# Attention phase: score block widths of a chunk's first row, SP queue order, output-projection units at slot H, and the last piece's exchange and low-part split

A Trainium2 kernel in raw Bass, reviewed for correctness before it was run.

## The reference

~~~python
import numpy as np
import jax
import jax.numpy as jnp
def _softmax(x, axis=-1):
    return jax.nn.softmax(x, axis=axis)
def _gelu(x):
    return jax.nn.gelu(x, approximate=True)
def _silu(x):
    return jax.nn.silu(x)
def _sigmoid(x):
    return jax.nn.sigmoid(x)
def _layernorm(x, axis=-1, eps=1e-05):
    m = jnp.mean(x, axis=axis, keepdims=True)
    v = jnp.var(x, axis=axis, keepdims=True)
    return (x - m) / jnp.sqrt(v + eps)
def _scatter_add(tgt, idx, src, axis=0):
    return tgt.at[idx].add(src)
def _segment_sum(src, seg, n):
    return jax.ops.segment_sum(src, seg, n)
kernel_name = 'mk_prb_d1_jaxref_r4_5a2ba7'
def setup_inputs(seed: int=0):
    np.random.seed(seed)
    _w = jnp.asarray
    def _L0_attn_setup():
        import jax, jax.numpy as jnp
        import numpy as np
        DIM = 512
        N_HEADS = 16
        KV_RANK = 128
        NOPE = 128
        ROPE = 64
        VDIM = 128
        QK_HEAD = NOPE + ROPE
        THETA = 10000.0
        EPS = 1e-06
        SCALE = QK_HEAD ** (-0.5)
        NEG_INF = -1e+30
        def precompute_freqs(seq_len, head_dim, theta=THETA):
            freqs = 1.0 / theta ** (np.arange(0, head_dim, 2, dtype=np.float32) / head_dim)
            ang = np.outer(np.arange(seq_len, dtype=np.float32), freqs)
            return (jnp.asarray(np.cos(ang)), jnp.asarray(np.sin(ang)))
        def apply_rope(x, cos, sin):
            x2 = x.reshape(*x.shape[:-1], -1, 2)
            x0, x1 = (x2[..., 0], x2[..., 1])
            c = cos[None, :, None, :]
            s = sin[None, :, None, :]
            r0 = x0 * c - x1 * s
            r1 = x0 * s + x1 * c
            return jnp.stack([r0, r1], axis=-1).reshape(x.shape)
        def rmsnorm(x, w, eps=EPS):
            rms = jnp.sqrt(jnp.mean(x * x, axis=-1, keepdims=True) + eps)
            return x / rms * w
        key = jax.random.key(seed)
        ks = jax.random.split(key, 5)
        B, S = (2, 512)
        sc = lambda n: 1.0 / np.sqrt(n)
        return {'x': jax.random.normal(ks[0], (B, S, DIM), jnp.float32), 'wq': jax.random.normal(ks[1], (N_HEADS * QK_HEAD, DIM), jnp.float32) * sc(DIM), 'wkv_a': jax.random.normal(ks[2], (KV_RANK + ROPE, DIM), jnp.float32) * sc(DIM), 'wkv_b': jax.random.normal(ks[3], (N_HEADS * (NOPE + VDIM), KV_RANK), jnp.float32) * sc(KV_RANK), 'wo': jax.random.normal(ks[4], (DIM, N_HEADS * VDIM), jnp.float32) * sc(N_HEADS * VDIM), 'kv_norm_w': jnp.ones((KV_RANK,), jnp.float32)}
    _L0_attn_in = _L0_attn_setup()
    def _L0_ffn_setup():
        import jax, jax.numpy as jnp
        import numpy as np
        B, S, D_IN, D_OUT = (4, 512, 512, 512)
        EPS = 1e-10
        key = jax.random.key(seed)
        kx, kw, kb = jax.random.split(key, 3)
        x = jax.random.normal(kx, (B, S, D_IN), dtype=jnp.float32)
        weight = jax.random.normal(kw, (D_OUT, D_IN), dtype=jnp.float32) * 0.02
        bias = jax.random.normal(kb, (D_OUT,), dtype=jnp.float32) * 0.02
        return {'x': x, 'weight': weight, 'bias': bias}
    _L0_ffn_in = _L0_ffn_setup()
    _d = {'L0_attn_x': _L0_attn_in['x'], 'L0_attn_wq': _L0_attn_in['wq'], 'L0_attn_wkv_a': _L0_attn_in['wkv_a'], 'L0_attn_wkv_b': _L0_attn_in['wkv_b'], 'L0_attn_wo': _L0_attn_in['wo'], 'L0_attn_kv_norm_w': _L0_attn_in['kv_norm_w'], 'L0_ffn_weight': _L0_ffn_in['weight'], 'L0_ffn_bias': _L0_ffn_in['bias']}
    _x0 = _d['L0_attn_x']
    _d['L0_attn_x'] = jax.random.normal(jax.random.fold_in(jax.random.key(seed), 1), (1, 2048, 512), dtype=_x0.dtype)
    del _x0
    return _d
def reference(L0_attn_x, L0_attn_wq, L0_attn_wkv_a, L0_attn_wkv_b, L0_attn_wo, L0_attn_kv_norm_w, L0_ffn_weight, L0_ffn_bias):
    def _L0_attn_ref(x, wq, wkv_a, wkv_b, wo, kv_norm_w):
        import jax, jax.numpy as jnp
        import numpy as np
        DIM = 512
        N_HEADS = 16
        KV_RANK = 128
        NOPE = 128
        ROPE = 64
        VDIM = 128
        QK_HEAD = NOPE + ROPE
        THETA = 10000.0
        EPS = 1e-06
        SCALE = QK_HEAD ** (-0.5)
        NEG_INF = -1e+30
        def precompute_freqs(seq_len, head_dim, theta=THETA):
            freqs = 1.0 / theta ** (np.arange(0, head_dim, 2, dtype=np.float32) / head_dim)
            ang = np.outer(np.arange(seq_len, dtype=np.float32), freqs)
            return (jnp.asarray(np.cos(ang)), jnp.asarray(np.sin(ang)))
        def apply_rope(x, cos, sin):
            x2 = x.reshape(*x.shape[:-1], -1, 2)
            x0, x1 = (x2[..., 0], x2[..., 1])
            c = cos[None, :, None, :]
            s = sin[None, :, None, :]
            r0 = x0 * c - x1 * s
            r1 = x0 * s + x1 * c
            return jnp.stack([r0, r1], axis=-1).reshape(x.shape)
        def rmsnorm(x, w, eps=EPS):
            rms = jnp.sqrt(jnp.mean(x * x, axis=-1, keepdims=True) + eps)
            return x / rms * w
        B, S, _ = x.shape
        cos, sin = precompute_freqs(S, ROPE)
        q = (x @ wq.T).reshape(B, S, N_HEADS, QK_HEAD)
        q_nope, q_pe = (q[..., :NOPE], q[..., NOPE:])
        q_pe = apply_rope(q_pe, cos, sin)
        kv = x @ wkv_a.T
        kv_lat, k_pe = (kv[..., :KV_RANK], kv[..., KV_RANK:])
        k_pe = apply_rope(k_pe[:, :, None, :], cos, sin)[:, :, 0, :]
        wkv_b_h = wkv_b.reshape(N_HEADS, NOPE + VDIM, KV_RANK)
        q_lat = jnp.einsum('bshd,hdc->bshc', q_nope, wkv_b_h[:, :NOPE])
        kv_cache = rmsnorm(kv_lat, kv_norm_w)
        scores = (jnp.einsum('bshc,btc->bsht', q_lat, kv_cache) + jnp.einsum('bshr,btr->bsht', q_pe, k_pe)) * SCALE
        causal = jnp.tril(jnp.ones((S, S), bool))
        scores = jnp.where(causal[None, :, None, :], scores, NEG_INF)
        attn = jax.nn.softmax(scores, axis=-1)
        out_lat = jnp.einsum('bsht,btc->bshc', attn, kv_cache)
        out = jnp.einsum('bshc,hdc->bshd', out_lat, wkv_b_h[:, NOPE:])
        return out.reshape(B, S, N_HEADS * VDIM) @ wo.T
    def _L0_ffn_ref(x, weight, bias):
        import jax, jax.numpy as jnp
        import numpy as np
        B, S, D_IN, D_OUT = (4, 512, 512, 512)
        EPS = 1e-10
        scale = jnp.mean(jnp.abs(weight))
        w_t = jnp.clip(jnp.round(weight / (scale + EPS)), -1.0, 1.0)
        w_ste = weight + jax.lax.stop_gradient(w_t * scale - weight)
        return jnp.einsum('bsi,oi->bso', x, w_ste) + bias
    x = L0_attn_x
    xn = _layernorm(x, axis=-1)
    x = x + _L0_attn_ref(xn, L0_attn_wq, L0_attn_wkv_a, L0_attn_wkv_b, L0_attn_wo, L0_attn_kv_norm_w) + _L0_ffn_ref(xn, L0_ffn_weight, L0_ffn_bias)
    return x
_drawn_inputs = setup_inputs
def setup_inputs(seed=0):
    import zlib
    import numpy as np
    out = dict(_drawn_inputs(seed))
    spreads = {'L0_attn_kv_norm_w': (1.0, 0.2)}
    factors = {'L0_ffn_bias': 3.017}
    for name, (base, spread) in spreads.items():
        noise = np.random.default_rng([zlib.crc32(name.encode()), seed]).standard_normal(out[name].shape)
        drawn = base * np.exp(spread * noise) if base else spread * noise
        out[name] = jnp.asarray(drawn.astype(out[name].dtype))
    for name, factor in factors.items():
        out[name] = (out[name] * factor).astype(out[name].dtype)
    return out
~~~

## The kernel before

This version passed the check below.

Parts that the change does not touch are left out, as marked.

~~~python
from contextlib import ExitStack
import numpy as np
import concourse.bass as bass
from concourse import mybir
ALU = mybir.AluOpType
ACT = mybir.ActivationFunctionType
AXX = mybir.AxisListType.X
F32 = mybir.dt.float32
F32R = mybir.dt.float32r
BF16 = mybir.dt.bfloat16
ENG = mybir.EngineType
P = 128
S = 2048
D = 512
H = 16
NOPE = 128
ROPE = 64
HALF = ROPE // 2
RANK = 128
VDIM = 128
QK = NOPE + ROPE
IT = D // P
CW = 512
NCH = S // CW
QB = CW // P
NT = S // P
SCALE = float(QK) ** -0.5
MASKED = -1.0e30
LN_EPS = 1e-5
RMS_EPS = 1e-6
FFN_EPS = 1e-10
LOWEST = -3.0e38
SCORE_RING = 3
ROW_RING = 3
HIGH_RING = 3
GROUP = 1024
HEADS = NCH * H
SLOTS = 2 * H + 4 * H
CHANGES = (H + 2, 2 * H + 3, 4 * H + 3)
def need(eng, sem, value):
    if value > 0:
        eng.wait_ge(sem, value)
def chunk_of(g):
    return g // H
def tiles_of(g):
    return QB * (chunk_of(g) + 1)
def tiles_before(g):
    j = chunk_of(g)
    return QB * H * (j * (j + 1) // 2) + QB * (j + 1) * (g - H * j)
def opens_chunk(g):
    return g % H == 0
def head_of(s):
    return s if s < 2 * H else H + s // 2
def piece_of(g, i):
    return g if g < 2 * H else 2 * (g - H) + i // 2
def last_piece(g):
    return piece_of(g, QB - 1)
def rows_of(s):
    return QB if s < 2 * H else QB // 2
def first_row(s):
    return 0 if s < 2 * H else 2 * (s % 2)
def opens_head(s):
    return s < SLOTS and first_row(s) == 0
def closes_head(s):
    return first_row(s) + rows_of(s) == QB
def piece_tiles(s):
    return QB * chunk_of(head_of(s)) + first_row(s) + rows_of(s)
def group_tiles(s, k):
    wide = GROUP // (P * rows_of(s))
    return wide * k, min(wide * (k + 1), piece_tiles(s))
def groups_of(s):
    return -(-piece_tiles(s) * rows_of(s) * P // GROUP)
def groups_before(s):
    return sum(groups_of(i) for i in range(s))
def phase(s):
# ... lines 76 to 82 left out
def split_place(s):
    last = value_unit(s + 2, groups_of(s) - 1)
    return (s + 2, last + 1) if last + 1 < units_of(s + 2) else (s + 3, 0)
def high_place(s, k):
    if k < HIGH_RING:
        if phase(s + 1) == 3 and k == 0:
# ... lines 89 to 93 left out
        return (s - 3,) if s >= 3 else ()
    if s < 2 * H:
        return s - 3, s - 2
    if s == 2 * H:
        return (2 * H - 3,)
    if s == 2 * H + 1:
        return (2 * H - 2,)
    return (s // 2 + H - 2,) if s % 2 == 0 and s > 2 * H else ()
def out_unit(s, g, i):
    if s < H:
        return (1, 1, 2, 3)[i]
    if s == H and g == s - 3:
        return i // 2
    if s <= 2 * H:
        return (None, None, 0, 1)[i] if g == s - 3 else (6, 7, None, None)[i]
    return 0 if s % 2 else (2 + i if phase(s) == 2 else (1, 2, 4, 5)[i])
def latent_unit(s, it):
    if s < 2 * H:
        return (1 + it // 2, 2 + it)[phase(s)]
    return it if s < SLOTS and closes_head(s) else None
def query_unit(s):
    if s < 2 * H:
        return (2, 6)[phase(s)]
    return 4 if s < SLOTS and closes_head(s) else None
def rotary_unit(s):
    return (1 if s == H - 1 else 0, 1 if s == 2 * H - 1 else 0, 3 if s == 4 * H - 2 else 2, 1)[phase(s)] if opens_head(s) else None
def rotate_ops(s, u):
    if not opens_head(s):
        return ()
    if phase(s) == 0:
# ... lines 124 to 140 left out
RAW = 2 * D + 2 * RANK
EARLY = 4
LATE = H - EARLY
BLOCKS = NT
PREP_STEPS = BLOCKS + 4
WEIGHT_STEPS = {1: 0, 2: 1, 5: 2, 6: 3, 9: 4, 10: 5, 13: 6, 14: 7}
PAIR_STEPS = {1: 0, 3: 1, 5: 2, 7: 3, 9: 4, 11: 5, 12: 6, 13: 7}
PAIRS = H // 2
QUERY_SEMAPHORES = ("wq_in", "rot_projected", "rot_read", "rot_added", "lat_projected", "q_high", "q_split", "qp_high", "qp_ready")
# ... lines 150 to 163 left out
def load_raw(eng, t, keep, stored, g):
    eng.dma_start(raw_of(keep, g), t["raw"][g]).then_inc(stored["raw"][g % ROW_RING], 16)
def build_prepare(nc, t, keep, stored):
    with ExitStack() as ctx:
        def sb(name, shape, dt=F32):
            return ctx.enter_context(nc.sbuf_tensor(name, shape, dt))
        def ps(name, shape):
            return ctx.enter_context(nc.psum_tensor(name, shape, F32))
        def sem(name):
            return ctx.enter_context(nc.semaphore(name))
# ... lines 174 to 281 left out
        def _(sp):
            def load_x(cc):
                sp.dma_start(x_in[cc % 2][:, :, :], x_chunks[NCH - 1 - cc]).then_inc(s_x[cc % 2], 16)
            def load_pair(k):
                sp.dma_start(wp_raw[k % 2][:, :, :], t["wpT"][PAIRS - 1 - k]).then_inc(s_wp_in[k % 2], 16)
# ... lines 287 to 310 left out
            for n in range(PREP_STEPS):
# ... lines 312 to 329 left out
                if n % QB == 3 and n // QB < NCH - 1:
                    cc = n // QB
                    sp.wait_ge(s_xT_l, QB * (cc + 1))
                    sp.dma_start(t["xT_scr"][NCH - 1 - cc], xT[cc % 2][:, :, :, :].bitcast(F32)).then_inc(s_xT_out[cc % 2], 16)
                if n >= QB and n % QB == 1 and n // QB <= NCH - 1:
                    cc = n // QB - 1
                    sp.wait_ge(s_acc, QB * (cc + 1))
                    sp.dma_start(t["acc_scr"][NCH - 1 - cc], acc[cc % 2][:, :, :]).then_inc(s_acc_out[cc % 2], 16)
            sp.wait_ge(s_wq_out, 16 * EARLY)
            sp.wait_ge(lat_projected, 1)
            sp.dma_start(Wq[:, :, :, :].bitcast(F32), t["wq_scr"][1]).then_inc(wq_in, 16)
            sp.wait_ge(s_wp_out[0], 16 * (PAIRS // 2))
            sp.wait_ge(s_xT_out[0], 16 * (NCH // 2))
            sp.wait_ge(s_acc_out[0], 16 * (NCH // 2))
        @block.gpsimd
        def _(pool):
# ... lines 346 to 366 left out
            def low_keys(m):
                b = m % QB
                pool.wait_ge(s_kpe_h, m + 1)
                pool.tensor_tensor(kpe[:, b, 1, :], roped[:, m % 2, :], kpe[:, b, 0, :].bitcast(F32),
                                   ALU.subtract).then_inc(s_kpe_l, 1)
                pool.wait_ge(s_vh, m + 1)
                pool.tensor_tensor(at(keep["V_l"], m, RANK), lat[:, b, :], at(keep["V_h"], m, RANK).bitcast(F32),
                                   ALU.subtract).then_inc(s_vl, 1)
            def add_rotary():
                pool.wait_ge(rot_read, 1)
                pool.tensor_tensor(rotated[:, :], rotated[:, :], rot_sin[:, :], ALU.add).then_inc(rot_added, 1)
            def low_rotary():
                pool.wait_ge(qp_high, 1)
                pool.wait_ge(s_vl, BLOCKS)
                pool.tensor_tensor(qp_l[0:ROPE, :], rotated[0:ROPE, :], qp_h[0:ROPE, :].bitcast(F32),
                                   ALU.subtract).then_inc(qp_ready, 1)
                pool.wait_ge(qp_ready, 1)
                pool.tensor_tensor(qp_l[ROPE:P, :], rotated[0:ROPE, :], qp_h[0:ROPE, :].bitcast(F32),
                                   ALU.subtract).then_inc(qp_ready, 1)
            def low_pair(k):
                pool.wait_ge(s_wp_h, k + 1)
                pool.tensor_tensor(Wp[k % 2][:, 1, :, :], wp_raw[k % 2][:, :, :], Wp[k % 2][:, 0, :, :].bitcast(F32),
                                   ALU.subtract).then_inc(s_wp_l, 1)
            pool.memset(minus_half[:, :], -0.5).then_inc(s_ones, 1)
            pool.wait_ge(s_ones, 2)
# ... lines 392 to 409 left out
        def _(act):
# ... lines 411 to 460 left out
            act.dma_start(w_ffn, t["ffnT"].rearrange("p a i -> p (a i)")).then_inc(s_ffn_in, 16)
            act.dma_start(rows, t["b_ffn"].rearrange("(a n) -> a n", a=1)).then_inc(s_const, 16)
            act.dma_start(norm_row, t["kv_norm_w"].rearrange("(a n) -> a n", a=1)).then_inc(s_const, 16)
            act.dma_start(mask_f32[:, :], t["mask"]).then_inc(s_const, 16)
# ... lines 465 to 493 left out
        def _(dve):
# ... lines 495 to 509 left out
            def x_low(m):
                cc, cols = m // QB, slice(m % QB * P, (m % QB + 1) * P)
                dve.wait_ge(s_xT_h, m + 1)
                dve.tensor_tensor(xT[cc % 2][:, 1, :, cols], pX[m % 2][:, :, :], xT[cc % 2][:, 0, :, cols].bitcast(F32),
                                  ALU.subtract).then_inc(s_xT_l, 1)
            def rotary_key(m):
                b, rotary = m % QB, pKV[m % 2][:, RANK:RANK + ROPE]
# ... lines 517 to 538 left out
            def low_keys_transposed(m):
                dve.wait_ge(s_kT_h, m + 1)
                dve.tensor_tensor(at(keep["Kn_l"], m, P), pK[:, 0:P], at(keep["Kn_h"], m, P).bitcast(F32),
                                  ALU.subtract).then_inc(s_kT_l, 1)
            def low_weights(w):
                dve.wait_ge(s_w_h, w + 1)
                if w % 2 == 0:
                    dve.tensor_tensor(Wq[:, 1, :, :], pQ, Wq[:, 0, :, :].bitcast(F32), ALU.subtract).then_inc(s_w_l, 1)
                else:
                    dve.tensor_tensor(Wv[:, 1, :], pW[:, :], Wv[:, 0, :].bitcast(F32), ALU.subtract).then_inc(s_w_l, 1)
            def rotate(op):
                if op == 0:
# ... lines 551 to 559 left out
            def split_query():
                dve.wait_ge(q_high, 1)
                dve.tensor_tensor(q_l[:, :], p_lat, q_h[:, :].bitcast(F32), ALU.subtract).then_inc(q_split, 1)
            def thresholds():
                dve.wait_ge(s_total, 1)
# ... lines 565 to 571 left out
            def ternary():
                dve.wait_ge(s_tern, 1)
                dve.scalar_tensor_tensor(out=w_tern, in0=w_ffn, scalar=wsum[:, 4:5], in1=w_pos,
                                         op0=ALU.is_lt, op1=ALU.subtract).then_inc(s_tern, 1)
            dve.memset(ones[:, :], 1.0).then_inc(s_ones, 1)
            for b in range(QB):
# ... lines 578 to 584 left out
            for n in range(PREP_STEPS):
# ... lines 586 to 591 left out
                if n == 0:
                    dve.wait_ge(s_kva_h, 2)
                    for i in range(2):
                        dve.tensor_tensor(kvaT_l[:, 2 * i:2 * i + 2, :], kva[i].rearrange("p (a c) -> p a c", a=2),
                                          kvaT_h[:, 2 * i:2 * i + 2, :].bitcast(F32), ALU.subtract).then_inc(s_kva_l, 1)
                    ternary()
                    dve.wait_ge(s_tables, 32)
# ... lines 599 to 624 left out
        def _(pe):
# ... lines 626 to 660 left out
            def weights(w):
                g = early_head(w)
                pe.wait_ge(s_raw[g % ROW_RING], 16 * raw_loads(g))
                need(pe, s_w_l, w)
                if w % 2 == 0:
# ... lines 666 to 677 left out
            pe.wait_ge(s_const, 16 * 4)
            pe.matmul(pKV[0][:, :], ones[0:1, :], rows, start=True, stop=True).then_inc(s_bcast, 1)
            pe.matmul(pKV[1][:, 0:RANK], ones[0:1, :], norm_row, start=True, stop=True).then_inc(s_bcast, 1)
            pe.wait_ge(s_abs, 1)
# ... lines 682 to 703 left out
def build_attention(nc, t, keep, stored):
    with ExitStack() as ctx:
        def sb(name, shape, dt=F32):
            return ctx.enter_context(nc.sbuf_tensor(name, shape, dt))
        def ps(name, shape=(P, 512)):
            return ctx.enter_context(nc.psum_tensor(name, list(shape), F32))
        def sem(name):
            return ctx.enter_context(nc.semaphore(name))
# ... lines 712 to 743 left out
        wv_in = sem("wv_in")
        exchanged = [sem(f"exchanged{i}") for i in range(2)]
        result_out = [sem(f"result_out{i}") for i in range(2)]
        scored = sem("scored")
        pv_done = sem("pv_done")
        out_projected = sem("out_projected")
        copied = sem("copied")
        maxed = sem("maxed")
        blocked = sem("blocked")
        o_split = sem("o_split")
        inverted = sem("inverted")
        accumulated = sem("accumulated")
        exped = sem("exped")
        p_high = sem("p_high")
        o_high = sem("o_high")
        cleared = sem("cleared")
        p_low = sem("p_low")
        wq_in, rot_projected, rot_read, rot_added, lat_projected, q_high, q_split, qp_high, qp_ready = (
            keep["query"][k] for k in QUERY_SEMAPHORES)
        wq_made = sem("wq_made")
        wq_high = sem("wq_high")
        wq_low = sem("wq_low")
        wq_kept = [sem(f"wq_kept{i}") for i in range(2)]
        wv_made = sem("wv_made")
        wv_high = sem("wv_high")
        wv_low = sem("wv_low")
        wv_kept = [sem(f"wv_kept{i}") for i in range(2)]
        block = ctx.enter_context(nc.Block())
        result = t["out"].rearrange("(c a p) o -> c p a o", a=QB, p=P)
        def slots(tensor, s):
            return tensor.rearrange("p (a t i q) -> p a t i q", a=4, i=rows_of(s), q=32)
        def group(s, k):
            first, end = group_tiles(s, k)
            i = slice(max(0, first - QB * chunk_of(head_of(s)) - first_row(s)), rows_of(s))
            high = slots(pT_h[(groups_before(s) + k) % HIGH_RING][:, :], s)[:, :, 0:end - first, i, :]
            return slots(pT[s % 2][:, :], s)[:, :, first:end, i, :], high
        def result_columns(tensor, s):
            cols = tensor[:, P * first_row(s):P * (first_row(s) + rows_of(s))]
# ... lines 782 to 786 left out
        def _(sp):
            def exchange(s, quarters):
                g, tiles = head_of(s), piece_tiles(s)
                sp.wait_ge(blocked, QB * g + first_row(s) + rows_of(s))
                need(sp, pv_done, groups_before(s - 1) if s >= 1 else 0)
                for a in quarters:
                    for r in range(4):
                        sp.dma_start(slots(pT[s % 2][32 * a:32 * (a + 1), :], s)[:, r, 0:tiles, :, :].bitcast(F32),
                                     slots(turned[s % 2][32 * r:32 * (r + 1), :], s)[:, a, 0:tiles, :, :]
                                     ).then_inc(exchanged[s % 2], 16)
            def load_rotary(g):
                sp.wait_ge(rot_projected, g // 2)
# ... lines 799 to 815 left out
            def load_next_x():
                for i in range(2):
                    sp.wait_ge(wq_kept[i], 16 * (LATE // 2))
                    sp.wait_ge(wv_kept[i], 16 * (LATE // 2))
                    sp.dma_start(next_x[i].bitcast(F32), t["xT_scr"][1][:, i, :, :]).then_inc(next_x_in, 16)
            def load_tables(j):
                sp.wait_ge(rot_read, H // 2 * j)
                sp.dma_start(cosT[:, :], t["cosT"][j]).then_inc(tables_in, 16)
                sp.dma_start(sinT[:, :], t["sinT"][j]).then_inc(tables_in, 16)
            def store_half(j, half):
                sp.wait_ge(accumulated, QB * (H * (j + 1) - 1) + 2 * half + 2)
                rows = slice(2 * half, 2 * half + 2)
                sp.dma_start(result[j][:, rows, :], acc[:, rows, :]).then_inc(result_out[half], 16)
            def load_residual(j, half):
                sp.wait_ge(result_out[half], 16 * j)
                rows = slice(2 * half, 2 * half + 2)
                sp.dma_start(acc[:, rows, :], t["acc_scr"][j][:, rows, :]).then_inc(acc_in[half], 16)
            def slot(s):
                if opens_head(s) and head_of(s) % H == H - 2 and chunk_of(head_of(s)) + 1 < NCH:
                    load_tables(chunk_of(head_of(s)) + 1)
                new = CHANGES.index(s) + 1 if s in CHANGES else None
                if new:
                    store_half(new - 1, 0)
                if new and new > 1:
                    store_half(new - 1, 1)
                if 1 <= s <= LATE and s - 1 + EARLY + ROW_RING < H:
                    load_weights(s - 1)
                if 1 <= s <= SLOTS:
                    exchange(s - 1, (0, 1))
                if 1 <= s <= LATE:
                    store_query_weights(s - 1)
                if s < 2 * H:
                    load_next_v(s)
                if new == 1:
                    store_half(new - 1, 1)
                    load_residual(new, 0)
                if 1 <= s <= SLOTS:
                    exchange(s - 1, (2,))
                if 1 <= s <= LATE:
                    store_value_weights(s - 1)
                if s == LATE + 1:
                    load_next_x()
                if new and new > 1:
                    load_residual(new, 0)
                if new:
                    load_residual(new, 1)
                if s >= 2 * H:
                    load_next_v(s)
                if opens_head(s) and head_of(s) % 2 and head_of(s) + 3 < HEADS:
                    load_rotary(head_of(s) + 3)
            def load_next_v(s):
                for g in out_heads(s):
                    if g + 1 < HEADS and out_unit(s, g, QB - 1) is not None:
                        load_v(g + 1)
            for i in range(2):
                sp.wait_ge(stored["wp"][i], 16 * (PAIRS // 2))
                sp.wait_ge(stored["acc"][i], 16 * ((NCH - i) // 2))
            sp.wait_ge(stored["wv"], 16 * EARLY)
            load_rotary(2)
            for s in range(SLOTS + 3):
                slot(s)
            for half in range(2):
                store_half(NCH - 1, half)
            for half in range(2):
                sp.wait_ge(result_out[half], 16 * NCH)
        @block.tensor
        def _(pe):
# ... lines 883 to 907 left out
            def make_query_weights(s):
                g = s + EARLY
                pe.wait_ge(stored["raw"][g % ROW_RING], 16 * raw_loads(g))
                pe.wait_ge(rot_read, (s + 1) // 2 + 1)
                need(pe, wq_low, s)
# ... lines 913 to 917 left out
                g = s + EARLY
                pe.wait_ge(q_split, s + 2)
                pe.matmul(p_lat[:, :], raw_values(keep, g), raw_output(keep, g), start=True, stop=True).then_inc(wv_made, 1)
            def product(out, weights, it, g):
                for k, (w, x) in enumerate(((0, 0), (0, 1), (1, 0))):
                    of = next_x[x][:, it, :] if g == H else xT[:, x, it, :]
                    mm = pe.matmul(out, weights[:, w, it, :], of, start=(it == 0 and k == 0),
                                   stop=(it == IT - 1 and k == 2))
                return mm
            def scores(g, u):
                j, p, n = chunk_of(g), g % 2, tiles_before(g) + u
                i, b = u // (j + 1), u % (j + 1)
                width = P * (i + 1) if b == j else CW
                if u == 0:
                    pe.wait_ge(q_split, g + 1)
                need(pe, copied, n - SCORE_RING + 1)
                rows, keys = slice(i * P, (i + 1) * P), slice(b * CW, b * CW + width)
                out = p_score[n % SCORE_RING]
                for k, (q, kk) in enumerate(((q_h, Kn_h), (q_h, Kn_l), (q_l, Kn_h), (qp_h, Kp), (qp_l, Kp))):
                    if u == 0 and k == 3:
                        pe.wait_ge(qp_ready, 2 * g + 2)
                    mm = pe.matmul(out[:, 0:width], q[p][:, rows], kk[:, keys], start=(k == 0),
                                   stop=(k == 4 and b < j))
                if b == j:
                    mm = pe.matmul(out[:, width - P:width], ident16[:, :], mask[:, :], start=False, stop=True)
                mm.then_inc(scored, 1)
            def values(s, k):
                g, n = head_of(s), groups_before(s) + k
                if k == 0:
                    need(pe, o_split, s)
                pe.wait_ge(p_low, n + 1)
                first, end = group_tiles(s, k)
                out = result_columns(p_out, s)
                for t in range(first, end):
                    i = max(0, t - QB * chunk_of(g) - first_row(s))
                    cols, rest = slice(i, rows_of(s)), slice(i - rows_of(s), None)
                    low, high = group(s, k)
                    for a, (v, pt) in enumerate(((V_h, high), (V_l, high), (V_h, low))):
                        mm = pe.matmul(out[:, :, cols, :], v[:, t, :], pt[:, :, t - first, rest, :],
                                       start=(t == 0 and a == 0), stop=(t == piece_tiles(s) - 1 and a == 2))
                mm.then_inc(pv_done, 1)
            def project_out(g, i):
                n = QB * g + i
# ... lines 961 to 963 left out
                need(pe, accumulated, n - 1)
                out, rows = p_result[n % 2], slice(i * P, (i + 1) * P)
                for k, (o, w) in enumerate(((o_h, 0), (o_h, 1), (o_l, 0))):
                    mm = pe.matmul(out[:, :], o[:, rows], Wv[:, w, :], start=(k == 0), stop=(k == 2))
                mm.then_inc(out_projected, 1)
            def slot(s):
                g = head_of(s) if s < SLOTS else HEADS
                for u in range(units_of(s)):
# ... lines 972 to 981 left out
                    for h in out_heads(s):
                        for i in range(QB):
                            if u == out_unit(s, h, i):
                                project_out(h, i)
                    for k in range(groups_of(s - 2) if s >= 2 and s - 2 < SLOTS else 0):
                        if u == value_unit(s, k):
                            values(s - 2, k)
                    if s < LATE and u == made_query_unit(s):
                        make_query_weights(s)
                    if s < LATE and u == QB - 1:
                        make_value_weights(s)
            for s in range(SLOTS + 3):
                slot(s)
        @block.vector
        def _(dve):
            def copy_scores(g, u):
                j, p, n = chunk_of(g), g % 2, tiles_before(g) + u
                i, b = u // (j + 1), u % (j + 1)
                width = P * (i + 1) if b == j else CW
                row = QB * g + i
                dve.wait_ge(scored, n + 1)
                if b == 0:
                    need(dve, blocked, row - ROW_RING + 1)
                dve.tensor_scalar(probs[row % ROW_RING][:, b * CW:b * CW + width], p_score[n % SCORE_RING][:, 0:width],
                                  SCALE, LOWEST, ALU.mult, ALU.max, accum_out=part_max[:, i, b:b + 1]).then_inc(copied, 1)
                if b == j:
                    dve.wait_ge(copied, n + 1)
                    need(dve, exped, row - QB * 2 + 1)
                    dve.tensor_reduce(neg_max[p][:, i:i + 1], part_max[:, i, 0:j + 1], AXX, ALU.max,
                                      negate=True).then_inc(maxed, 1)
            def turn_row(g, i):
                row, tiles = QB * g + i, QB * chunk_of(g) + i + 1
                dve.wait_ge(exped, row + 1)
                s = piece_of(g, i)
                if i == first_row(s) and s >= 2:
                    dve.wait_ge(exchanged[s % 2], 256 * (s // 2))
                if row == 0:
                    dve.wait_ge(cleared, 2)
                for first in range(0, tiles, 8):
                    t8 = slice(first, min(first + 8, tiles))
                    rows = probs[row % ROW_RING][:, P * t8.start:P * t8.stop]
                    to = slots(turned[s % 2][:, :], s)[:, :, t8, i - first_row(s), :]
                    last = dve.transpose(to.rearrange("p a t q -> p t a q"),
                                         rows.rearrange("p (t a q) -> p t a q", a=4, q=32))
# ... lines 1026 to 1039 left out
            def split_query(g):
                p = g % 2
                dve.wait_ge(q_high, g + 1)
                dve.tensor_tensor(q_l[p][:, :], p_lat[:, :], q_h[p][:, :].bitcast(F32), ALU.subtract).then_inc(q_split, 1)
            def split_output(s):
                dve.wait_ge(o_high, s + 1)
                dve.tensor_tensor(query_columns(o_l, s), result_columns(p_out, s), query_columns(o_h, s).bitcast(F32),
                                  ALU.subtract).then_inc(o_split, 1)
            def low_query_weights(s):
                dve.wait_ge(wq_high, s + 1)
                dve.tensor_tensor(Wq_stage[s % 2][:, 1, :], p_rot[:, :], Wq_stage[s % 2][:, 0, :].bitcast(F32),
                                  ALU.subtract).then_inc(wq_low, 1)
            def low_value_weights(s):
                dve.wait_ge(wv_high, s + 1)
                dve.tensor_tensor(Wv_stage[s % 2][:, 1, :], p_lat[:, :], Wv_stage[s % 2][:, 0, :].bitcast(F32),
                                  ALU.subtract).then_inc(wv_low, 1)
            def invert(g):
                dve.wait_ge(exped, QB * (g + 1))
                need(dve, accumulated, QB * (g - 3))
                dve.reciprocal(inv_sum[g % 4][:, :], row_sum[g % 2][:, :]).then_inc(inverted, 1)
            def accumulate(g, i):
                if i == 0:
                    dve.wait_ge(inverted, g + 1)
                if opens_chunk(g) and i % 2 == 0:
                    need(dve, acc_in[i // 2], 16 * chunk_of(g))
                dve.wait_ge(out_projected, QB * g + i + 1)
                dve.scalar_tensor_tensor(out=acc[:, i, :], in0=p_result[(QB * g + i) % 2][:, :],
                                         scalar=inv_sum[g % 4][:, i:i + 1], in1=acc[:, i, :],
                                         op0=ALU.mult, op1=ALU.add).then_inc(accumulated, 1)
            def slot(s):
                g = head_of(s) if s < SLOTS else HEADS
                for u in range(units_of(s)):
                    if s < SLOTS:
                        copy_scores(g, unit_of_head(s, u))
                    for old in (s - 3, s - 2):
                        if 0 <= old < SLOTS and (s, u) == split_place(old):
                            split_output(old)
                    for old in (s - 1, s):
                        if 0 <= old < LATE and (s, u) == (old, 3):
                            low_value_weights(old)
                        if 0 <= old < LATE and (s, u) == split_query_weights_place(old):
                            low_query_weights(old)
                    if 1 <= s <= SLOTS and u == 0:
                        turn_row(head_of(s - 1), first_row(s - 1) + rows_of(s - 1) - 1)
                        if closes_head(s - 1):
                            invert(head_of(s - 1))
                    if g % 2 and g + 1 < HEADS:
                        for op in rotate_ops(s, u):
                            rotate(g + 1, op)
                    if u == query_unit(s) and g + 1 < HEADS:
                        split_query(g + 1)
                    for h in out_heads(s):
                        for i in range(QB):
                            if u == out_unit(s, h, i):
                                accumulate(h, i)
                    for i in range(rows_of(s) - 1 if s < SLOTS else 0):
                        if u == row_unit(s, i):
                            turn_row(g, first_row(s) + i)
            for s in range(SLOTS + 3):
                slot(s)
        @block.scalar
        def _(act):
            def exp_row(g, i):
                p, width, row = g % 2, P * (QB * chunk_of(g) + i + 1), QB * g + i
                act.wait_ge(maxed, row + 1)
                need(act, inverted, g - 1)
                act.activation(probs[row % ROW_RING][:, 0:width], probs[row % ROW_RING][:, 0:width], ACT.Exp,
                               bias=neg_max[p][:, i:i + 1], scale=1.0,
                               accum_out=row_sum[p][:, i:i + 1]).then_inc(exped, 1)
            def exchange_last(s):
                g, tiles = head_of(s), piece_tiles(s)
                act.wait_ge(blocked, QB * g + first_row(s) + rows_of(s))
                need(act, pv_done, groups_before(s - 1) if s >= 1 else 0)
                for r in range(4):
                    act.dma_start(slots(pT[s % 2][96:P, :], s)[:, r, 0:tiles, :, :].bitcast(F32),
                                  slots(turned[s % 2][32 * r:32 * (r + 1), :], s)[:, 3, 0:tiles, :, :]
                                  ).then_inc(exchanged[s % 2], 16)
            def high_group(s, k):
                n = groups_before(s) + k
                if k == 0:
                    act.wait_ge(exchanged[s % 2], 256 * (s // 2 + 1))
                need(act, pv_done, n - HIGH_RING + 1)
                low, high = group(s, k)
                act.activation(high.rearrange("p r t i q -> p r t (i q)"),
                               low.bitcast(F32).rearrange("p r t i q -> p r t (i q)"), ACT.Copy).then_inc(p_high, 1)
            def high_output(s):
                act.wait_ge(pv_done, groups_before(s + 1))
                need(act, out_projected, QB * head_of(s))
                act.activation(query_columns(o_h, s), result_columns(p_out, s), ACT.Copy).then_inc(o_high, 1)
            def load_chunk(j, half):
# ... lines 1130 to 1193 left out
            for i in range(2):
                act.wait_ge(stored["xT"][i], 16 * ((NCH - i) // 2))
            for s in range(SLOTS + 3):
                slot(s)
        @block.gpsimd
        def _(pool):
# ... lines 1200 to 1204 left out
            def low_rotary(g):
# ... lines 1206 to 1210 left out
                pool.tensor_tensor(qp_l[p][0:ROPE, :], rotated[own, :], qp_h[p][own, :].bitcast(F32),
                                   ALU.subtract).then_inc(qp_ready, 1)
                pool.wait_ge(qp_ready, issued["rotary"] + 1)
                pool.tensor_tensor(qp_l[p][ROPE:P, :], rotated[own, :], qp_h[p][own, :].bitcast(F32),
                                   ALU.subtract).then_inc(qp_ready, 1)
                issued["rotary"] += 2
            def low_group(s, k):
                pool.wait_ge(p_high, groups_before(s) + k + 1)
                need(pool, qp_ready, issued["rotary"])
                low, high = group(s, k)
                pool.tensor_tensor(low.rearrange("p r t i q -> p r t (i q)"),
                                   low.bitcast(F32).rearrange("p r t i q -> p r t (i q)"),
                                   high.bitcast(F32).rearrange("p r t i q -> p r t (i q)"),
                                   ALU.subtract).then_inc(p_low, 1)
                issued["low"] += 1
            def slot(s):
                g = head_of(s) if s < SLOTS else HEADS
                for u in range(units_of(s)):
                    if u == rotary_add_unit(s) and g % 2 and g + 1 < HEADS:
                        add_rotary(g + 1)
                    for old in (s - 2, s - 1):
                        for k in range(groups_of(old) if 0 <= old < SLOTS else 0):
                            if (s, u) == high_place(old, k):
                                low_group(old, k)
                    if u == rotary_high_unit(s) and g + 1 < HEADS:
                        low_rotary(g + 1)
            pool.wait_ge(qp_ready, 2)
            for i in range(2):
                pool.memset(turned[i][:, :], 0.0).then_inc(cleared, 1)
            pool.wait_ge(cleared, 2)
            for s in range(SLOTS + 3):
                slot(s)
def build(nc, t):
    with ExitStack() as ctx:
        def sb(name, shape, dt=F32):
            return ctx.enter_context(nc.sbuf_tensor(name, shape, dt))
        keep = {
            "ident16": sb("ident16", [P, P], BF16),
            "mask": sb("mask_bf16", [P, P], BF16),
            "rotated": sb("rotated", [P, CW]),
            "rot_sin": sb("rot_sin", [P, CW]),
            "probs": [sb(f"probs{i}", [P, S]) for i in range(ROW_RING)],
# ... lines 1253 to 1267 left out
        keep["query"] = {k: ctx.enter_context(nc.semaphore(k)) for k in QUERY_SEMAPHORES}
        stored = {k: ctx.enter_context(nc.semaphore(f"{k}_stored")) for k in ("wq", "wv")}
        for k in ("xT", "acc", "wp"):
            stored[k] = [ctx.enter_context(nc.semaphore(f"{k}_stored{i}")) for i in range(2)]
        stored["raw"] = [ctx.enter_context(nc.semaphore(f"raw_in{i}")) for i in range(ROW_RING)]
        stored["tables"] = ctx.enter_context(nc.semaphore("first_tables_in"))
# ... lines 1274 to 1301 left out
_INS = {"x": "L0_attn_x", "wq": "L0_attn_wq", "wkv_a": "L0_attn_wkv_a", "wkv_b": "L0_attn_wkv_b",
        "wo": "L0_attn_wo", "kv_norm_w": "L0_attn_kv_norm_w", "w_ffn": "L0_ffn_weight", "b_ffn": "L0_ffn_bias"}
def kernel(**inputs):
# ... lines 1305 to 1312 left out
    for name, a in arrays.items():
        t[name] = nc.dram_tensor(f"in_{name}", a.shape, F32, kind="ExternalInput").ap()
        feeds[f"in_{name}"] = a
    t["out"] = nc.dram_tensor("out_0", (S, D), F32, kind="ExternalOutput").ap()
    for name, shape, dt in (("xT_scr", (NCH, P, 2, IT, CW), F32), ("acc_scr", (NCH, P, QB, D), F32),
                            ("wq_scr", (H, P, 2, IT, P), F32), ("wp_scr", (H // 2, P, 2, IT, P), F32),
                            ("wv_scr", (H, P, 2, D), F32)):
        t[name] = nc.dram_tensor(name, shape, dt, kind="Internal").ap()
# ... lines 1321 to 1324 left out
~~~

## The change

The change removes narrow score matmuls by re-cutting the last two key blocks of each chunk's first row from 512+128 to 384+256 keys. On the SP queue it issues the next output weight earlier in slots H to 2H-1 and moves the rotary-table load to the end of its slot. It also delays head 13's output projections by one unit at slot H. For the last piece it shares work to shorten the tail: ACT takes a second exchange quarter, and VectorE takes the odd low-part groups from GpSimd under a new semaphore.

~~~diff
--- before.py
+++ after.py
@@ -46,8 +46,12 @@
     return QB * (chunk_of(g) + 1)
 def tiles_before(g):
     j = chunk_of(g)
     return QB * H * (j * (j + 1) // 2) + QB * (j + 1) * (g - H * j)
+def score_keys(j, i, b):
+    if i == 0 and j > 0 and b >= j - 1:
+        return (CW * (j - 1), 3 * P) if b < j else (CW * j - P, 2 * P)
+    return CW * b, P * (i + 1) if b == j else CW
 def opens_chunk(g):
     return g % H == 0
 def head_of(s):
     return s if s < 2 * H else H + s // 2
@@ -102,9 +106,9 @@
 def out_unit(s, g, i):
     if s < H:
         return (1, 1, 2, 3)[i]
     if s == H and g == s - 3:
-        return i // 2
+        return 1 + i // 2
     if s <= 2 * H:
         return (None, None, 0, 1)[i] if g == s - 3 else (6, 7, None, None)[i]
     return 0 if s % 2 else (2 + i if phase(s) == 2 else (1, 2, 4, 5)[i])
 def latent_unit(s, it):
@@ -757,8 +761,9 @@
         p_high = sem("p_high")
         o_high = sem("o_high")
         cleared = sem("cleared")
         p_low = sem("p_low")
+        last_low = sem("last_low")
         wq_in, rot_projected, rot_read, rot_added, lat_projected, q_high, q_split, qp_high, qp_ready = (
             keep["query"][k] for k in QUERY_SEMAPHORES)
         wq_made = sem("wq_made")
         wq_high = sem("wq_high")
@@ -830,27 +835,29 @@
                 sp.wait_ge(result_out[half], 16 * j)
                 rows = slice(2 * half, 2 * half + 2)
                 sp.dma_start(acc[:, rows, :], t["acc_scr"][j][:, rows, :]).then_inc(acc_in[half], 16)
             def slot(s):
-                if opens_head(s) and head_of(s) % H == H - 2 and chunk_of(head_of(s)) + 1 < NCH:
-                    load_tables(chunk_of(head_of(s)) + 1)
                 new = CHANGES.index(s) + 1 if s in CHANGES else None
                 if new:
                     store_half(new - 1, 0)
                 if new and new > 1:
                     store_half(new - 1, 1)
                 if 1 <= s <= LATE and s - 1 + EARLY + ROW_RING < H:
                     load_weights(s - 1)
                 if 1 <= s <= SLOTS:
-                    exchange(s - 1, (0, 1))
+                    exchange(s - 1, (0,))
+                if H <= s < 2 * H:
+                    load_next_v(s)
+                if 1 <= s <= SLOTS:
+                    exchange(s - 1, (1,))
                 if 1 <= s <= LATE:
                     store_query_weights(s - 1)
-                if s < 2 * H:
+                if s < H:
                     load_next_v(s)
                 if new == 1:
                     store_half(new - 1, 1)
                     load_residual(new, 0)
-                if 1 <= s <= SLOTS:
+                if 1 <= s < SLOTS:
                     exchange(s - 1, (2,))
                 if 1 <= s <= LATE:
                     store_value_weights(s - 1)
                 if s == LATE + 1:
@@ -860,8 +867,10 @@
                 if new:
                     load_residual(new, 1)
                 if s >= 2 * H:
                     load_next_v(s)
+                if opens_head(s) and head_of(s) % H == H - 2 and chunk_of(head_of(s)) + 1 < NCH:
+                    load_tables(chunk_of(head_of(s)) + 1)
                 if opens_head(s) and head_of(s) % 2 and head_of(s) + 3 < HEADS:
                     load_rotary(head_of(s) + 3)
             def load_next_v(s):
                 for g in out_heads(s):
@@ -926,13 +935,13 @@
                 return mm
             def scores(g, u):
                 j, p, n = chunk_of(g), g % 2, tiles_before(g) + u
                 i, b = u // (j + 1), u % (j + 1)
-                width = P * (i + 1) if b == j else CW
+                first, width = score_keys(j, i, b)
                 if u == 0:
                     pe.wait_ge(q_split, g + 1)
                 need(pe, copied, n - SCORE_RING + 1)
-                rows, keys = slice(i * P, (i + 1) * P), slice(b * CW, b * CW + width)
+                rows, keys = slice(i * P, (i + 1) * P), slice(first, first + width)
                 out = p_score[n % SCORE_RING]
                 for k, (q, kk) in enumerate(((q_h, Kn_h), (q_h, Kn_l), (q_l, Kn_h), (qp_h, Kp), (qp_l, Kp))):
                     if u == 0 and k == 3:
                         pe.wait_ge(qp_ready, 2 * g + 2)
@@ -944,9 +953,14 @@
             def values(s, k):
                 g, n = head_of(s), groups_before(s) + k
                 if k == 0:
                     need(pe, o_split, s)
-                pe.wait_ge(p_low, n + 1)
+                if s < SLOTS - 1:
+                    pe.wait_ge(p_low, n + 1)
+                elif k % 2:
+                    pe.wait_ge(last_low, k // 2 + 1)
+                else:
+                    pe.wait_ge(p_low, n - k // 2 + 1)
                 first, end = group_tiles(s, k)
                 out = result_columns(p_out, s)
                 for t in range(first, end):
                     i = max(0, t - QB * chunk_of(g) - first_row(s))
@@ -996,14 +1010,14 @@
         def _(dve):
             def copy_scores(g, u):
                 j, p, n = chunk_of(g), g % 2, tiles_before(g) + u
                 i, b = u // (j + 1), u % (j + 1)
-                width = P * (i + 1) if b == j else CW
+                first, width = score_keys(j, i, b)
                 row = QB * g + i
                 dve.wait_ge(scored, n + 1)
                 if b == 0:
                     need(dve, blocked, row - ROW_RING + 1)
-                dve.tensor_scalar(probs[row % ROW_RING][:, b * CW:b * CW + width], p_score[n % SCORE_RING][:, 0:width],
+                dve.tensor_scalar(probs[row % ROW_RING][:, first:first + width], p_score[n % SCORE_RING][:, 0:width],
                                   SCALE, LOWEST, ALU.mult, ALU.max, accum_out=part_max[:, i, b:b + 1]).then_inc(copied, 1)
                 if b == j:
                     dve.wait_ge(copied, n + 1)
                     need(dve, exped, row - QB * 2 + 1)
@@ -1052,8 +1066,16 @@
             def low_value_weights(s):
                 dve.wait_ge(wv_high, s + 1)
                 dve.tensor_tensor(Wv_stage[s % 2][:, 1, :], p_lat[:, :], Wv_stage[s % 2][:, 0, :].bitcast(F32),
                                   ALU.subtract).then_inc(wv_low, 1)
+            def low_of_last(k):
+                n = groups_before(SLOTS - 1) + k
+                dve.wait_ge(p_high, n + 1)
+                low, high = group(SLOTS - 1, k)
+                dve.tensor_tensor(low.rearrange("p r t i q -> p r t (i q)"),
+                                  low.bitcast(F32).rearrange("p r t i q -> p r t (i q)"),
+                                  high.bitcast(F32).rearrange("p r t i q -> p r t (i q)"),
+                                  ALU.subtract).then_inc(last_low, 1)
             def invert(g):
                 dve.wait_ge(exped, QB * (g + 1))
                 need(dve, accumulated, QB * (g - 3))
                 dve.reciprocal(inv_sum[g % 4][:, :], row_sum[g % 2][:, :]).then_inc(inverted, 1)
@@ -1082,8 +1104,11 @@
                     if 1 <= s <= SLOTS and u == 0:
                         turn_row(head_of(s - 1), first_row(s - 1) + rows_of(s - 1) - 1)
                         if closes_head(s - 1):
                             invert(head_of(s - 1))
+                    for k in range(1, groups_of(SLOTS - 1), 2):
+                        if (s, u) == high_place(SLOTS - 1, k):
+                            low_of_last(k)
                     if g % 2 and g + 1 < HEADS:
                         for op in rotate_ops(s, u):
                             rotate(g + 1, op)
                     if u == query_unit(s) and g + 1 < HEADS:
@@ -1109,12 +1134,13 @@
             def exchange_last(s):
                 g, tiles = head_of(s), piece_tiles(s)
                 act.wait_ge(blocked, QB * g + first_row(s) + rows_of(s))
                 need(act, pv_done, groups_before(s - 1) if s >= 1 else 0)
-                for r in range(4):
-                    act.dma_start(slots(pT[s % 2][96:P, :], s)[:, r, 0:tiles, :, :].bitcast(F32),
-                                  slots(turned[s % 2][32 * r:32 * (r + 1), :], s)[:, 3, 0:tiles, :, :]
-                                  ).then_inc(exchanged[s % 2], 16)
+                for a in (2, 3) if s == SLOTS - 1 else (3,):
+                    for r in range(4):
+                        act.dma_start(slots(pT[s % 2][32 * a:32 * (a + 1), :], s)[:, r, 0:tiles, :, :].bitcast(F32),
+                                      slots(turned[s % 2][32 * r:32 * (r + 1), :], s)[:, a, 0:tiles, :, :]
+                                      ).then_inc(exchanged[s % 2], 16)
             def high_group(s, k):
                 n = groups_before(s) + k
                 if k == 0:
                     act.wait_ge(exchanged[s % 2], 256 * (s // 2 + 1))
@@ -1229,9 +1255,9 @@
                     if u == rotary_add_unit(s) and g % 2 and g + 1 < HEADS:
                         add_rotary(g + 1)
                     for old in (s - 2, s - 1):
                         for k in range(groups_of(old) if 0 <= old < SLOTS else 0):
-                            if (s, u) == high_place(old, k):
+                            if (s, u) == high_place(old, k) and not (old == SLOTS - 1 and k % 2):
                                 low_group(old, k)
                     if u == rotary_high_unit(s) and g + 1 < HEADS:
                         low_rotary(g + 1)
             pool.wait_ge(qp_ready, 2)
~~~

## The check

The check is the build for the chip, then a run in the instruction-level simulator with its race detector on. The run must end, and the outputs must be finite and agree with the reference within bounds. The ways it can end:

A. it passes
B. a data race: two accesses to the same memory (SBUF, PSUM or DRAM) that nothing orders, a PSUM bank conflict among them
C. a semaphore race: a wait that different increments can meet, or an increment or clear that is not ordered with a wait and can change what the wait sees
D. deadlock or hang: instructions wait on each other for ever, whether the build finds the cycle, the simulator stops, or the run times out
E. NaN or inf turns up in an output or on the way
F. wrong values: finite, but they differ from the reference by more than the check allows
G. a read of memory that was never written or still holds another tile's data, or an access out of bounds
H. the build refuses the kernel: no space, an operand or instruction that the hardware rules do not allow, or a check of the builder such as low-precision accumulation
I. the chip stops the program with an error

## The review, before the run

**Last piece, low parts.** Piece 95 has 16 tiles and 2 rows, so `groups_of(95)` is 4. Let G = `groups_before(95)`.
- Pool now does k=0 and k=2, so `p_low` reaches G+1 and G+2. PE waits for `n - k // 2 + 1`, which is G+1 at k=0 and G+2 at k=2.
- DVE does k=1 and k=3, so `last_low` reaches 1 and 2. PE waits for `k // 2 + 1`, which is 1 and 2.
- No other engine increments `last_low`.

**Data ordering.** `low_of_last` waits `p_high >= n + 1`. ACT raises that after it has waited for the full `exchanged` count, so the DMA data and the high part are both ordered before DVE. PE gets them transitively through `last_low`. The high buffer of (95,0) is reused by (95,3), guarded by `need(act, pv_done, n - HIGH_RING + 1)`. That implies values(95,0) and so Pool's read. The groups are disjoint tile ranges of `pT`, and the operand views are those Pool used, with three free dimensions.

**DVE can now block on ACT.** This is the main new deadlock risk.
- `low_of_last(1)` needs ACT high(95,1), which needs `pv_done >= G-1`, meaning values(94,2) on PE.
- At slot 96, PE may first run `project_out(62,2)` at unit 4 and (62,3) at unit 5. These need `accumulated` from DVE units 1 and 2.
- A cycle needs group 1 placed at unit 2 or earlier. High(95,1) can only follow the exchange, which follows `turn_row` at (96,0), and values(94,2), so a sensible placement is late in the slot or after it.
- At slot 97 there are no projections. `split_output(94)` precedes `low_of_last` in DVE's unit order, so (95,3) waits only on earlier work.

**Exchange counts.** For piece 95, SP issues quarters 0 and 1 (`1 <= s < SLOTS` drops quarter 2) and ACT issues quarters 2 and 3. That is 16 DMAs × 16 = 256, matching `256 * (s // 2 + 1)`. Both issuers wait on `blocked` and `pv_done`. Other pieces keep 12+4 DMAs.

**Score blocks.** For i=0, j>0 the ranges are [512(j-1), 512j-128) and [512j-128, 512j+128). They are contiguous and end on the diagonal tile. The mask still lands on `out[:, width - P:width]`. PE and DVE call the same `score_keys`. Both `part_max` entries are written, and the `blocked` wait at b==0 covers the whole `probs` row. Widths 384 and 256 fit one PSUM bank.

**SP order.**
- `load_next_v` runs once per slot: s<H, H≤s<2H or s≥2H. It already stood before quarter 2, so a complete exchange already depended on it, and moving it before quarter 1 adds no new kind of edge.
- `load_tables` keeps its `rot_read` wait. It runs at the end of slots 14, 30 and 60, and its users are in slots 15, 31 and 62. Nothing SP waits for there belongs to those later slots.

**`out_unit` at s=16.** Head 13 moves from units 0,0,1,1 to 1,1,2,2.
- Order against head 14 (units 6,7) holds.
- (13,2) and (13,3) need `accumulated` of 53 and 54, which DVE supplies at (16,1).
- `high_output(14)` needs `out_projected` 56, now from PE (16,2). That would cycle only if `split_place(14)` were (16,1) or earlier, so value group 1 would have to sit at unit 0. Values(14,0) itself waits for the split of piece 13, which makes this implausible.
- `load_v(14)`, and so exchange(15), now waits on PE (16,2). Latent products of head 17 also start at that unit (`2 + it`). If ACT issued head 17's `Wq` or chunk load after high(15,0), there would be a cycle. `lat_projected` for head 16 is reached in slot 15, and `next_x` exists to hide the chunk load, so early issue is very likely.

**Least trusted place:** this chain at slot 16, because the ACT placement is not shown.

**Numerics.** The arithmetic is unchanged apart from the engine doing an fp32 subtract.

A 0.83, B 0.04, C 0.02, D 0.07, E 0.005, F 0.015, G 0.01, H 0.005, I 0.005.

Forecast: A

## The result

The version passed the check. It also gave the right result on a Trainium2 chip.

## Which parts matter

Each of these was run through the same check:

- the change without its part at lines 934 to 948 (from `rows, keys = slice(i * P, (i + 1) * P), slice(b * CW, b * CW + width)`) of the kernel before: failed with a data race ("RaceCondition: Single-core race (core 0) / READ(pT1) without proper synchronization with prior op WRITE(pT1) which is DVE instruction #2111, but this READ is only synchronized with DVE instructions through #2110. / Prior Instruction I-18479 : DVE TensorTensor wait:S[p_high]>=318 out=[dt.float32r@pT1_set+256:[[4096, 128], [1024, 4], [1, 256]]] in=[dt.float32@pT1_set+256:[[4096, 128], [1024, 4], [1, 256]], dt.float32@pT_h2_set:[[1024, 128], [1, 1024]]] op=AluOpType.subtract  update:S[last_low]++1")
- the change without its part at lines 1086 to 1233 (from `if g % 2 and g + 1 < HEADS:`) of the kernel before: deadlocked ("DeadlockException: Deadlock detected! / simulate(): machine quiescent with 41 timeline(s) still parked — deadlock: /   core 0 I-14034: parked on DeviceAcquire { device: Engine { engine: PE, component: WAIT_STAGE }, role: OTHER, parts: DeviceParts { mask: 65535, mode: 0 } }")

## Why

The version passes because the last piece's changed producers and waits agree to the count. Two runs with a part left out show what happens when they do not.

**Counts.** `groups_of` gives 2 for pieces 0 to 15, 4 for 16 to 31, 3 for 32 to 63 and 4 for 64 to 95. So `groups_before(95)` is 32 + 64 + 96 + 124 = 316, and the last piece owns groups 316 to 319.

**Low parts.** GpSimd skips odd groups through `not (old == SLOTS - 1 and k % 2)`, so `p_low` ends at 318.
- For k=0 and k=2, PE's `pe.wait_ge(p_low, n - k // 2 + 1)` asks for 317 and 318.
- For k=1 and k=3, `pe.wait_ge(last_low, k // 2 + 1)` asks for 1 and 2, which only VectorE's `low_of_last` supplies.

The first run kept the split but restored the old `pe.wait_ge(p_low, n + 1)`. The old score-key slice came back in the same part.
- At k=1 PE then asks for 318. GpSimd reaches that with k=2, whatever VectorE has done.
- The race names exactly this group. It shows `wait:S[p_high]>=318`, which is 317 + 1. It shows `pT1_set+256`, which is tile 4 at 64 elements per tile. It shows `pT_h2_set`, since 317 % 3 is 2.
- The message does not name the reading engine. In the printed code the remaining reader is PE's `values`.
- By count, k=2 would next have asked for 319, which never comes (not run).

**VectorE's inputs.** `dve.wait_ge(p_high, n + 1)` follows ACT's `act.wait_ge(exchanged[s % 2], 256 * (s // 2 + 1))`. DMA data and high part are therefore both done first. The race detector accepted this in the passing run.

**Exchange.** SP drops quarter 2 of piece 95 through `if 1 <= s < SLOTS`, and ACT adds it through `for a in (2, 3) if s == SLOTS - 1 else (3,)`. The wait is 256 × 48 = 12288, and the 47 earlier odd pieces supply 12032.

The second run removed ACT's quarter 2, VectorE's calls and GpSimd's skip together.
- `exchanged[1]` then stops at 12032 + 192 = 12224.
- ACT's slot order is in lines left out, but ACT must issue its share before it waits in `high_group(95, 0)`, or the passing version would hang too. GpSimd's `low_group(95, 0)` follows `p_high`, and PE's `values(95, 0)` follows `p_low`.
- PE therefore waits for GpSimd, GpSimd for ACT, and ACT for four DMAs that no engine issues.
- The missing `last_low` increments would have stopped PE later in any case.
- The printed line says only that a PE instruction is parked. The chain comes from the counts.

**Scores.** PE and VectorE both take `first, width` from `score_keys`. The two blocks meet at 512j − 128, and the second ends at 512j + 128. So `out[:, width - P:width]` is still the diagonal tile. Changing only one side would pair scores with the wrong keys. The first run did revert PE's key slice, though not its width, but the race ended it before any comparison, so the effect on the values was not seen.

**Slot 16.** Head 13 now projects at units 1, 1, 2, 2. Its last two projections need `accumulated` of 53 and 54, which VectorE supplies at unit 1. `high_output(14)` needs `out_projected` of 56, supplied at unit 2. A `split_place(14)` at unit 1 would close a cycle (not run). The passing run shows that this schedule closes none.

**Not settled.** No run leaves out the SP reordering, the later `load_tables` or the `out_unit` shift alone. Whether any of them is needed, and what time the change saves, is not shown.

## On a chip

The result states that this version also gave the right output on a Trainium2 chip, which covers the engine and DMA timing of that run only. The Trainium skill's page "DMA: Bandwidth & Descriptors" says that only a DMA's full semaphore count means all its data has landed. The code waits for the whole 256 per piece, and `turn_row` waits for the earlier pieces' full count on the same semaphore before it refills `turned`, so this wait does not rest on the order in which one piece's SP and ACT DMAs finish.

## The review in hindsight

The forecast was right. The deciding step was counting both halves of the last piece: `p_low` to G+1 and G+2 against `n - k // 2 + 1`, `last_low` to 1 and 2 against `k // 2 + 1`, and 16 DMAs against `256 * (s // 2 + 1)`. The two runs with a part left out broke at these counts, one as a race on group k=1 and one as a deadlock.

The review also followed the new dependence of VectorE on ACT back to `pv_done >= G-1` and stated which placement would close a cycle.

It gave its least trust to slot 16, where ACT's order stands in lines left out, so that doubt was fair. The passing run settles it for this schedule.

One thing could have gone further. G stayed a symbol, and the review did not ask what the old PE wait would have done. With G = 316, `n + 1` at k=1 is 318, which GpSimd's k=2 satisfies. That shows the new PE wait to be the line that prevents a race.

## What to carry to other kernels

When a sequence of producers is split between two engines, recount every consumer's wait against each engine's own increments. An old threshold can be met by the wrong producer, which the first run reported as a race. When DMAs move from one issuer to another, add up the increments of both issuers for that trip: in the second run one quarter was issued by neither, by arithmetic its count stays 64 short, and the run deadlocked. Put real numbers into the counts, because the semaphore value, offset and buffer in a race message can then be matched to one group.
